# A change to a kernel

A Trainium2 kernel in raw Bass. Each change is traced through the code before it is run; then its result is given, and at the end why.

## The inputs

From the reference program:

~~~python
kernel_name = 'mk_flamingo_gated_d4_seqx_r4_1de105'
~~~

The reference program's inputs, by name, type and shape:

~~~text
x: float32 [16, 128, 256]
ctx_1024: float32 [16, 128, 256]
mask_Bx1xSxS2_ff1: float32 [16, 1, 128, 128]
g_xattn: float32 [4]
g_ffn: float32 [4]
L0_ffn_w_q: float32 [256, 512]
L0_ffn_w_k: float32 [256, 512]
L0_ffn_w_gate: float32 [256, 64]
L0_ffn_value_experts: float32 [8, 8, 256, 64]
L0_ffn_output_experts: float32 [8, 8, 64, 256]
L1_ffn_weight_q: int8 [256, 256]
L1_ffn_weight_scale: float32 [256]
L1_ffn_bias: float32 [256]
L2_xattn_Wq: float32 [256, 256]
L2_xattn_bq: float32 [256]
L2_xattn_Wk: float32 [256, 256]
L2_xattn_bk: float32 [256]
L2_xattn_Wv: float32 [256, 256]
L2_xattn_bv: float32 [256]
L2_xattn_Wp: float32 [256, 256]
L2_xattn_bp: float32 [256]
L2_xattn_r_w_bias: float32 [1, 1, 16, 16]
L2_xattn_r_r_bias: float32 [1, 1, 16, 16]
L2_xattn_Wo: float32 [256, 256]
L2_xattn_bo: float32 [256]
L2_ffn_U1: float32 [256, 64]
L2_ffn_V1: float32 [64, 1024]
L2_ffn_b1: float32 [1024]
L2_ffn_U2: float32 [1024, 64]
L2_ffn_V2: float32 [64, 256]
L2_ffn_b2: float32 [256]
L3_xattn_Wq: float32 [256, 256]
L3_xattn_bq: float32 [256]
L3_xattn_Wk: float32 [256, 256]
L3_xattn_bk: float32 [256]
L3_xattn_Wv: float32 [256, 256]
L3_xattn_bv: float32 [256]
L3_xattn_Wo: float32 [256, 256]
L3_xattn_bo: float32 [256]
L3_ffn_router: float32 [256, 8]
L3_ffn_experts_gate: float32 [8, 256, 128]
L3_ffn_experts_up: float32 [8, 256, 128]
L3_ffn_experts_down: float32 [8, 128, 256]
L3_ffn_shared_gate: float32 [256, 256]
L3_ffn_shared_up: float32 [256, 256]
L3_ffn_shared_down: float32 [256, 256]
~~~

## The kernel

This version passes the check below. Parts that the changes do not touch are left out, as marked.

~~~python
from contextlib import ExitStack
import math
import numpy as np
import concourse.bass as bass
from concourse import mybir
ALU = mybir.AluOpType
ACT = mybir.ActivationFunctionType
AX = mybir.AxisListType
F32 = mybir.dt.float32
F32R = mybir.dt.float32r
BF16 = mybir.dt.bfloat16
I32 = mybir.dt.int32
I8 = mybir.dt.int8
B = 16
S = 128
D = 256
DT = D // 128
H = 16
HD = D // H
# ... lines 20 to 24 left out
    base = (np.arange(0, HD, 2, dtype=f) + f(0.4 * HD)) / f(1.4 * HD)
# ... lines 26 to 29 left out
    sign = np.tile(np.array([-1.0, 1.0], f), half)
# ... lines 31 to 47 left out
def after(n):
    return n + PRIME
def loads(n, parity, transfers=1):
    return after(n * (8 * transfers) + (16 - 8 * parity) * transfers)
# ... lines 52 to 60 left out
    step(0, 0, tail=False)
# ... lines 62 to 70 left out
    step(B, 0, ahead=False, front=False, middle=False)
# ... lines 72 to 74 left out
    step(0, 0, tail=False)
# ... lines 76 to 88 left out
    step(B, 0, ahead=False, front=False, middle=False)
def in_four_phases(engine, step, chunk=lambda b, expert, kind: None):
    step(-1, 1, middle=False, tail=False, end=False)
    step(0, 0, tail=False, end=False)
    chunk(0, 0, 0)
    step(1, 1, end=False)
# ... lines 95 to 108 left out
    step(B, 0, ahead=False, front=False, middle=False)
# ... lines 110 to 119 left out
    step(0, 0, behind=False)
# ... lines 121 to 126 left out
    step(B, 0, front=False, main=False)
# ... lines 128 to 158 left out
def banks_in_order(ctx, nc, prefix, names):
    return {n: ctx.enter_context(nc.psum_tensor(f"{prefix}_{n}", [128, 512], F32)) for n in names}
class Kernel:
    def __init__(self, nc, ins, out):
        self.nc, self.ins, self.out = nc, ins, out
# ... lines 164 to 190 left out
        sb = lambda n, s: ctx.enter_context(nc.sbuf_tensor(f"{name}_{n}", s, F32))
        sem = lambda n: k.semaphore(ctx, f"{name}_{n}")
# ... lines 193 to 212 left out
def stage_retention(k, x_in, x_out, next_weights):
    nc = k.nc
    with ExitStack() as ctx:
        sb = lambda n, s, t=F32: ctx.enter_context(nc.sbuf_tensor("ret_" + n, s, t))
        ps = lambda n, s, t=F32: ctx.enter_context(nc.psum_tensor("ret_" + n, s, t))
        sem = lambda n: k.semaphore(ctx, "ret_" + n)
# ... lines 219 to 221 left out
        cT = [sb(f"cT{u}", [128, 2, DT, S]) for u in range(2)]
# ... lines 223 to 241 left out
        tables_in, decay_in = sem("tables_in"), sem("decay_in")
        x_loaded, cT_loaded, c_loaded, res_loaded = ([sem(f"{n}{u}") for u in range(2)] for n in (
# ... lines 244 to 251 left out
        with nc.Block() as block:
# ... lines 253 to 408 left out
            def _(pe):
                k.prime_share(pe, 3)
                def step(b, u, ahead=True, front=True, middle=True, tail=True, end=True):
# ... lines 412 to 420 left out
                    if middle:
# ... lines 422 to 424 left out
                        for half in range(2):
                            for r in range(4):
                                rows = slice(32 * r, 32 * r + 32)
# ... lines 428 to 450 left out
MH = 8
MD = 64
# ... lines 453 to 458 stand in the diff
        sb = lambda n, s, t=F32: ctx.enter_context(k.nc.sbuf_tensor("moa_" + n, s, t))
        self.ins = k.ins
# ... lines 461 to 471 left out
    def load_chunk(self, engine, staging, e, kind, loaded):
        if kind == 0:
            engine.dma_start(staging[0][:, :, :], self.ins["w_value"][:, bass.ds(e, 1), :].rearrange(
                "(t p) a n -> p t (a n)", p=128)).then_inc(loaded[0], 16)
        else:
            engine.dma_start(staging[1][:, :, :], self.ins["w_out"][:, bass.ds(e, 1), :, :].rearrange(
                "p a m n -> p (a m) n")).then_inc(loaded[1], 16)
# ... lines 479 to 514 stand in the diff
        nc = k.nc
        sb = lambda n, s: ctx.enter_context(nc.sbuf_tensor(f"dist_{n}", s, F32))
        sem = lambda n: k.semaphore(ctx, f"dist_{n}")
        self.k, self.xo, self.xo_ready, self.dist = k, xo, xo_ready, dist
        self.c, self.cT = [sb(f"c{u}", [128, D]) for u in range(2)], [sb(f"cT{u}", [128, DT, S]) for u in range(2)]
# ... lines 520 to 523 left out
        self.norms, self.raw, self.d2, self.root, self.floor, self.safe, self.quot = (
            sb(n, [128, S]) for n in ("norms", "raw", "d2", "root", "floor", "safe", "quot"))
# ... lines 526 to 528 left out
        self.c_loaded, self.d_stored = ([sem(f"{n}{u}") for u in range(2)] for n in ("c_loaded", "d_stored"))
        self.ones_set, self.yT_ps, self.yT_ready, self.aa_ready, self.products, self.square, self.root_ready = map(sem, (
            "ones_set", "yT_ps", "yT_ready", "aa_ready", "products", "square", "root_ready"))
        self.newton, self.d_ready, self.table_in = map(sem, ("newton", "d_ready", "table_in"))
# ... lines 533 to 540 stand in the diff
    def statistics(self, dve, n, v):
# ... lines 542 to 546 left out
    def transpose(self, pe, n):
        pe.wait_ge(self.ln.xn_ready, after(n + 1))
        for t in range(DT):
            last = pe.transpose(self.t_at[:, 128 * t:128 * t + 128], self.ln.xn[:, 128 * t:128 * t + 128], self.k.ident[:, :])
        last.then_inc(self.yT_ps, 1)
    def copy_transposed(self, act, n, v):
        act.wait_ge(self.c_loaded[v], loads(n, v, 2))
        act.wait_ge(self.square, after(n * 3))
        act.wait_ge(self.aa_ready, after(n))
        act.activation(self.csq[:, :], self.c[v][:, :], ACT.Square, accum_out=self.aa[:, v:v + 1]).then_inc(self.aa_ready, 1)
# ... lines 557 to 568 left out
    def squares(self, dve, n, v):
# ... lines 570 to 573 left out
        dve.scalar_tensor_tensor(self.raw[:, :], self.ab_at, -2.0, self.norms[:, :], ALU.mult, ALU.add).then_inc(self.square, 1)
        dve.wait_ge(self.square, after(n * 3 + 2))
        dve.wait_ge(self.d_ready, after(n))
        dve.tensor_scalar(self.d2[:, :], self.raw[:, :], 0.0, None, ALU.max).then_inc(self.square, 1)
    def take_root(self, act, n):
        act.wait_ge(self.square, after(n * 3 + 3))
        act.wait_ge(self.d_ready, after(n))
        act.activation(self.root[:, :], self.d2[:, :], ACT.Sqrt).then_inc(self.root_ready, 1)
        act.wait_ge(self.table_in, after(n))
        act.activation(self.table_pull[:, :], self.k.eps[:, :], ACT.Exp).then_inc(self.table_in, 1)
    def newton_step(self, dve, n, v):
        dve.wait_ge(self.root_ready, after(n + 1))
        dve.tensor_scalar(self.floor[:, :], self.root[:, :], self.TINY, None, ALU.max).then_inc(self.newton, 1)
        dve.wait_ge(self.newton, after(n * 3 + 1))
        dve.reciprocal(self.safe[:, :], self.floor[:, :]).then_inc(self.newton, 1)
        dve.wait_ge(self.newton, after(n * 3 + 2))
# ... lines 590 to 596 stand in the diff
    with ExitStack() as ctx:
        sb = lambda n, s, t=F32: ctx.enter_context(nc.sbuf_tensor("moa_" + n, s, t))
        ps = lambda n, s, t=F32: ctx.enter_context(nc.psum_tensor("moa_" + n, s, t))
        sem = lambda n: k.semaphore(ctx, "moa_" + n)
# ... lines 601 to 612 left out
        z_top, tied, key, key_top = sb("z_top", [128, MH]), sb("tied", [128, MH, E]), sb("key", [128, MH, E]), sb("key_top", [128, MH])
# ... lines 614 to 627 left out
        t_ps = ps("t_ps", [128, 512])
# ... lines 629 to 647 left out
        with nc.Block() as block:
# ... lines 649 to 810 left out
            def _(act):
                k.prime_share(act, 2)
                def step(b, u, front=True, main=True, behind=True):
                    nu = 1 - u
                    if main:
# ... lines 816 to 821 left out
                        for j in range(2):
                            act.wait_ge(max_ready, after(b * 2 + (j + 1)))
                            for m in range(4):
                                act.activation(prob[:, j, m], att[:, j, m], ACT.Exp, bias=nmax[:, j, m:m + 1],
                                               accum_out=total[:, j, m:m + 1]).then_inc(prob_ready, 1)
# ... lines 827 to 857 left out
            def _(pe):
# ... lines 859 to 865 left out
                def step(b, u, front=True, main=True, behind=True):
# ... lines 867 to 934 left out
                    if front:
# ... lines 936 to 938 left out
                        for m in range(4):
                            for j in range(2):
                                rows = slice(64 * j, 64 * j + 64)
# ... lines 942 to 948 left out
BIG = 1.0e30
# ... lines 950 to 952 left out
class ContextProjection:
    VD = HD + 1
    COLUMNS = H // 2 * VD
    def __init__(self, k, ctx, weights, projected):
        nc = k.nc
        sb = lambda n, s: ctx.enter_context(nc.sbuf_tensor(f"proj_{n}", s, F32))
        sem = lambda n: k.semaphore(ctx, f"proj_{n}")
        self.k, self.weights, self.projected = k, weights, projected
        self.cT = [sb(f"cT{u}", [128, DT, S]) for u in range(2)]
# ... lines 962 to 971 left out
        self.row_zeroed, self.setup, self.bias_set = map(sem, ("row_zeroed", "setup", "bias_set"))
# ... lines 973 to 1037 left out
def stage_warp(k, dist, costs, steps, path, context_weights, projected):
    nc = k.nc
    with ExitStack() as ctx:
        sb = lambda n, s, t=F32: ctx.enter_context(nc.sbuf_tensor("warp_" + n, s, t))
# ... lines 1042 to 1057 stand in the diff
        tables_in, bulk, entry_ready, entry_T, onehot_ready = map(sem, (
            "tables_in", "bulk", "entry_ready", "entry_T", "onehot_ready"))
        projection = ContextProjection(k, ctx, context_weights, projected)
        with ExitStack() as forward:
            sbf = lambda n, s, t=F32: forward.enter_context(nc.sbuf_tensor("warpf_" + n, s, t))
# ... lines 1063 to 1069 stand in the diff
                    for (t0, t1), landed in zip(LOADS, dist_in):
                        sp.dma_start(dd[:, t0:t1, :].rearrange("p t n -> p (t n)"),
                                     Wave.lanes(dist)[:, t0 * COLUMNS:t1 * COLUMNS]).then_inc(landed, 16)
# ... lines 1073 to 1115 stand in the diff
                def _(act):
                    k.prime_share(act, 2)
                    for n in range(2):
# ... lines 1119 to 1149 stand in the diff
                            dve.wait_ge(handed_on, after(first // ROWS))
                            for t in range(first, first + ROWS):
                                row(t)
                            if first + ROWS < T:
                                hand_on(first)
        with ExitStack() as bulk_ctx:
            sbb = lambda n, s, t=F32: bulk_ctx.enter_context(nc.sbuf_tensor("warpb_" + n, s, t))
            low = sbb("lowb", [128, B, S])
            go_left = sbb("go_left", [128, B * S + 8])
            stay, diag = sbb("stay", [128, B, S]), sbb("diag", [128, B, S])
            nxt = sbb("nxt", [128, B * S])
# ... lines 1161 to 1184 stand in the diff
                    dve.wait_ge(bulk, after(2))
                    dve.tensor_tensor(stay[:, :, :], cost[:, :, 0:S], low[:, :, :], ALU.is_ge).then_inc(bulk, 1)
                    dve.tensor_tensor(entered[:, :, :], iota_b, diag[:, :, :], ALU.subtract).then_inc(bulk, 1)
                    dve.wait_ge(bulk, after(4))
                    dve.tensor_tensor(masked[:, :, :], entered[:, :, :], stay[:, :, :], ALU.mult).then_inc(bulk, 1)
                    dve.wait_ge(bulk, after(5))
# ... lines 1191 to 1207 stand in the diff
                    dve.wait_ge(bulk, after(7))
                    dve.tensor_tensor_scan(path[:, ::-1], go_left[:, 1:B * S + 1][:, ::-1],
# ... lines 1210 to 1224 stand in the diff
    QMAX, QMIN, QEPS = 127.0, -128.0, 1e-6
# ... lines 1226 to 1232 stand in the diff
    w_scale, bias = sb("w_scale", [128, D]), sb("bias", [128, D])
# ... lines 1234 to 1242 left out
    with ExitStack() as banks:
        held = banks_in_order(banks, nc, "int8", ("of_next0", "of_next1", "of_next2", "of_next3", "of_next4", "e_ps", "t_ps", "a_ps"))
        e_ps, t_ps, a_ps = held["e_ps"], held["t_ps"], held["a_ps"]
    in_loaded = [sem(f"in_loaded{u}") for u in range(2)]
# ... lines 1247 to 1257 stand in the diff
                sp.wait_ge(xa_ready, after(b + 3))
                load(b + 4, u)
# ... lines 1260 to 1264 left out
        sp.dma_start(w_scale[:, :], k.ins["L1_ffn_weight_scale"].rearrange("(a n) -> a n", a=1).to_broadcast([128, D])).then_inc(weights_in, 16)
        sp.dma_start(bias[:, :], k.ins["L1_ffn_bias"].rearrange("(a n) -> a n", a=1).to_broadcast([128, D])).then_inc(weights_in, 16)
        load(1, 1)
        yield "setup"
# ... lines 1269 to 1274 stand in the diff
        pool.tensor_copy(w[:, :, :], w8[:, :, :].bitcast(I8)).then_inc(weights_cast, 1)
        def step(b, u, ahead=True, front=True, middle=True, tail=True):
            if ahead:
                ln.inverse_root(pool, b + 2)
            if middle:
                pool.wait_ge(xab_ready, after(b + 1))
                pool.wait_ge(scaled_ready, after(b + 1))
                pool.wait_ge(x_stored[u], stores(b, u))
                pool.tensor_tensor(xo[u][:, :], scaled[:, u, :], xab[:, u, :], ALU.add).then_inc(xo_ready, 1)
            if ahead:
                pool.wait_ge(xa_ready, after(b + 3))
                pool.wait_ge(xo_ready, after(b + 1))
                pool.tensor_tensor(xab[:, u, :], xa[:, u, :], gated_bias[:, :], ALU.add).then_inc(xab_ready, 1)
        pool.wait_ge(setup, after(3))
        step(-2, 0, front=False, middle=False, tail=False)
        yield from in_deep_phases(pool, step)
    def scalar(act):
        yield "setup"
        for w_later in later_weights:
            w_later.load(act)
        act.wait_ge(setup, after(3))
        def step(b, u, ahead=True, front=True, middle=True, tail=True):
            if front:
                act.wait_ge(qT_ps, after(b + 2))
                act.wait_ge(acc_done, after(b + 1))
                act.activation(qT[:, :, :], t_ps[:, 0:D].rearrange("p (t s) -> p t s", s=S), ACT.Identity,
                               bias=minus_round[:, :]).then_inc(qT_ready, 1)
        yield from in_deep_phases(act, step)
    def vector(dve):
        def step(b, u, ahead=True, front=True, middle=True, tail=True):
            nu = 1 - u
            n = b + 1
# ... lines 1307 to 1313 stand in the diff
                                         ALU.mult, ALU.add).then_inc(xa_ready, 1)
            if front:
                dve.wait_ge(ln.xn_ready, after(n + 1))
                dve.tensor_reduce(amax[:, :], ln.xn[:, :], AX.X, ALU.max, apply_absolute_value=True).then_inc(step_done, 1)
# ... lines 1318 to 1320 left out
            if front:
                dve.wait_ge(step_done, after(n * 5 + 1))
                dve.tensor_scalar(scale[:, nu:nu + 1], amax[:, :], QEPS, 1.0 / QMAX, ALU.max, ALU.mult).then_inc(step_done, 1)
            if middle:
                dve.wait_ge(acc_done, after(b + 1))
                dve.wait_ge(xo_ready, after(b - 1))
                dve.scalar_tensor_tensor(scaled[:, u, :], a_ps[:, 0:D], scale[:, u:u + 1], scaled_weight[:, :],
                                         ALU.mult, ALU.mult).then_inc(scaled_ready, 1)
            if front:
# ... lines 1330 to 1332 left out
                dve.tensor_scalar(shifted[:, :], ln.xn[:, :], inv[:, :], ROUND, ALU.mult, ALU.add).then_inc(step_done, 1)
# ... lines 1334 to 1338 left out
        dve.tensor_scalar(scaled_weight[:, :], w_scale[:, :], k.gates[:, 5:6], None, ALU.mult).then_inc(setup, 1)
        dve.tensor_scalar(gated_bias[:, :], bias[:, :], k.gates[:, 5:6], None, ALU.mult).then_inc(setup, 1)
        step(-2, 0, front=False, middle=False, tail=False)
# ... lines 1342 to 1350 stand in the diff
                expand(b + 3, nu)
            if front:
                pe.wait_ge(step_done, after(b * 5 + 10))
                pe.wait_ge(qT_ready, after(b + 1))
                for t in range(DT):
                    last = pe.transpose(t_ps[:, 128 * t:128 * t + 128], clipped[:, 128 * t:128 * t + 128], k.ident[:, :])
# ... lines 1357 to 1359 left out
                for t in range(DT):
# ... lines 1361 to 1366 stand in the diff
        yield from in_deep_phases(pe, step)
# ... lines 1368 to 1379 left out
    return np.ascontiguousarray(np.concatenate([np.sin(st), np.cos(st)], axis=-1).astype(f).T)
class AttentionWeights:
    def __init__(self, k, ctx, layer, relative, side):
        sb = lambda n, s: ctx.enter_context(k.nc.sbuf_tensor(f"{layer}_{n}", s, F32, side=side))
        self.ins, self.layer, self.relative = k.ins, layer, relative
# ... lines 1385 to 1393 left out
    def load(self, engine):
        w = lambda n: self.ins[f"{self.layer}_xattn_{n}"]
        column = lambda a: a.rearrange("(t p) -> p t", p=128)
# ... lines 1397 to 1411 left out
def stage_attention(k, ctx, before, x_in, x_out, layer, gate, relative, weights, projected, bounce=None):
    nc = k.nc
    SCALE = 1.0 / math.sqrt(HD)
    VD = HD + 1
    HALF = H // 2
    WIDE = 128
    PLANE = S * (S + 1)
    sb = lambda n, s, t=F32: ctx.enter_context(nc.sbuf_tensor(f"{layer}_{n}", s, t))
    sem = lambda n: k.semaphore(ctx, f"{layer}_{n}")
# ... lines 1421 to 1439 left out
    if relative:
        zero = sb("zero", [128, 1])
        mask = [sb(f"mask{u}", [128, S]) for u in range(2)]
        wp, sinT, bp, rw, rr = weights.wp, weights.sinT, weights.bp, weights.rw, weights.rr
# ... lines 1444 to 1468 left out
    column = lambda h: h % HALF * VD
    parity = lambda n: [sem(f"{n}{u}") for u in range(2)]
    x_loaded, res_loaded, x_stored = map(parity, ("x_loaded", "res_loaded", "x_stored"))
    setup, pe_ps = sem("setup"), sem("pe_ps")
# ... lines 1473 to 1521 left out
        def step(b, u, ahead=True, front=True, middle=True, tail=True):
# ... lines 1523 to 1570 left out
        def step(b, u, ahead=True, front=True, middle=True, tail=True):
# ... lines 1572 to 1626 left out
        def step_relative(b, u, ahead=True, front=True, middle=True, tail=True):
# ... lines 1628 to 1682 left out
        def step_plain(b, u, ahead=True, front=True, middle=True, tail=True):
# ... lines 1684 to 1709 left out
        step = step_relative if relative else step_plain
# ... lines 1711 to 1772 left out
        def step_relative(b, u, ahead=True, front=True, middle=True, tail=True):
# ... lines 1774 to 1797 left out
        def step_plain(b, u, ahead=True, front=True, middle=True, tail=True):
# ... lines 1799 to 1831 left out
        step = step_relative if relative else step_plain
# ... lines 1833 to 1906 left out
        def step_relative(b, u, ahead=True, front=True, middle=True, tail=True):
# ... lines 1908 to 1940 left out
        def step_plain(b, u, ahead=True, front=True, middle=True, tail=True):
# ... lines 1942 to 1971 left out
        step = step_relative if relative else step_plain
# ... lines 1973 to 1999 left out
        sb = lambda n, s: ctx.enter_context(k.nc.sbuf_tensor("lr_" + n, s, F32))
        self.ins = k.ins
# ... lines 2002 to 2016 left out
    sb = lambda n, s, t=F32: ctx.enter_context(nc.sbuf_tensor("lr_" + n, s, t))
    sem = lambda n: k.semaphore(ctx, "lr_" + n)
# ... lines 2019 to 2028 left out
    t_ps, p_ps, q_ps, o_ps = (held[n] for n in ("t_ps", "p_ps", "q_ps", "o_ps"))
    h_ps = [held[f"h_ps{j}"][:, :].rearrange("p (m s) -> p m s", s=S) for j in range(2)]
    x_loaded, res_loaded, x_stored = ([sem(f"{n}{u}") for u in range(2)] for n in ("x_loaded", "res_loaded", "x_stored"))
    ones_set, xT_ps, xT_ready, p_done, p_ready, h_done, h_ready, q_done, q_ready, out_done, xo_ready = map(sem, (
        "ones_set", "xT_ps", "xT_ready", "p_done", "p_ready", "h_done", "h_ready", "q_done", "q_ready", "out_done", "xo_ready"))
# ... lines 2034 to 2046 left out
        def step(b, u, ahead=True, front=True, middle=True, tail=True):
# ... lines 2048 to 2079 left out
        def step(b, u, ahead=True, front=True, middle=True, tail=True):
# ... lines 2081 to 2119 left out
        def step(b, u, ahead=True, front=True, middle=True, tail=True):
# ... lines 2121 to 2171 left out
        self.ins = k.ins
# ... lines 2173 to 2180 left out
        sb = lambda n, s, t=F32: ctx.enter_context(k.nc.sbuf_tensor("mix_" + n, s, t))
# ... lines 2182 to 2213 left out
def stage_mixture_ffn(k, ctx, before, x_in, x_out, weights):
    nc = k.nc
    sb = lambda n, s, t=F32: ctx.enter_context(nc.sbuf_tensor("mix_" + n, s, t))
    sem = lambda n: k.semaphore(ctx, "mix_" + n)
# ... lines 2218 to 2228 left out
    first, both, coef = sb("first", [128, E]), sb("both", [128, E]), sb("coef", [128, E])
# ... lines 2230 to 2234 left out
    t_ps, o_ps = held["t_ps"], held["o_ps"]
# ... lines 2236 to 2238 left out
    iota_in, table_in = sem("iota_in"), sem("table_in")
    in_loaded = [sem(f"in_loaded{u}") for u in range(2)]
# ... lines 2241 to 2321 left out
        def step(b, u, front=True, main=True):
# ... lines 2323 to 2360 left out
        def step(b, u, front=True, main=True):
# ... lines 2362 to 2392 left out
        def step(b, u, front=True, main=True):
# ... lines 2394 to 2445 left out
def build(nc, ins, out):
    k = Kernel(nc, ins, out)
    with ExitStack() as ctx:
        sb = lambda n, s, t=F32: ctx.enter_context(nc.sbuf_tensor(n, s, t))
        sem = lambda n: ctx.enter_context(nc.semaphore(n))
        k.ident = sb("ident", [128, 128])
# ... lines 2452 to 2457 left out
        def scratch(name, shape):
            return nc.dram_tensor(name, shape, F32).ap()
        def x_after(n):
            return out if n == LAYERS - 1 else scratch(f"x_after_{n}", (B, S, D))
        x = x_after(0)
        with ExitStack() as switch_ctx:
            switch_weights = SwitchWeights(k, switch_ctx)
            stage_retention(k, ins["x"], x, switch_weights)
# ... lines 2466 to 2472 stand in the diff
        L3_weights, L2_weights = AttentionWeights(k, ctx, "L3", False, "left"), AttentionWeights(k, early, "L2", True, "right")
        x, x_in = x_after(3), x
        costs = scratch("costs", (B, S, S))
        steps, path = scratch("steps", (B, S, S)), early.enter_context(nc.sbuf_tensor("path", [128, B * S], F32, side="right"))
# ... lines 2477 to 2501 left out
def kernel(**inputs):
# ... lines 2503 to 2507 left out
    arrays = {n: _np.ascontiguousarray(a) for n, a in inputs.items()}
    cT = _np.ascontiguousarray(_np.swapaxes(arrays["ctx_1024"], 1, 2))
# ... lines 2510 to 2512 left out
    arrays.update(c_q_rot=q_rot, c_k_rot=k_rot, c_decay=decay, c_ident=_np.eye(128, dtype=_np.float32),
                  c_pair_mask=pair_masks())
    arrays["w_value"] = _np.ascontiguousarray(arrays.pop("L0_ffn_value_experts").transpose(2, 0, 1, 3).reshape(D, E, HK))
    arrays["w_out"] = _np.ascontiguousarray(
        arrays.pop("L0_ffn_output_experts").reshape(E, HK // 128, 128, D).transpose(2, 0, 1, 3))
    arrays["c_causal"] = _np.where(_np.arange(S)[None, :] > _np.arange(S)[:, None], MASKED, 0.0).astype(_np.float32)
# ... lines 2519 to 2526 stand in the diff
    ins = {n: nc.dram_tensor(f"in_{n}_dram", a.shape, _mybir.dt.from_np(a.dtype), kind="ExternalInput").ap()
           for n, a in arrays.items()}
# ... lines 2529 to 2532 left out
~~~

## The check

Each version is built for the chip and then run in the instruction-level simulator with its race detector on. The run must end, and the outputs must be finite and agree with the reference within bounds. A version can fail by a data race, a semaphore race, a deadlock, NaN or inf, wrong values, a read of memory that it has not written, or a refusal by the build. The simulator fills memory that was never written with NaN and refuses most reads of bytes that still belong to an earlier tile.

## Change 1, to the kernel above

~~~diff
--- before.py
+++ after.py
@@ -453,6 +453,15 @@
 E = 8
 HK = MH * MD
 MASKED = -1.0e30
+def wave_edges():
+    leftmost = np.arange(128)[:, None] % Wave.BLOCKS == 0
+    return np.concatenate([np.where(leftmost, 0.0, BIG), np.where(leftmost, BIG, 0.0)], axis=1).astype(np.float32)
+def meeting_tables():
+    f, column = np.float32, np.arange(S)[None, :]
+    batch, lower = np.arange(2 * B)[:, None] // 2, np.arange(2 * B)[:, None] % 2
+    return np.concatenate([batch * S + column, np.where(lower, column + 1, S - column), np.where(lower, 1, -1),
+                           np.where(lower, batch * S - 1, batch * S + S), 1 - lower, lower,
+                           batch == np.arange(B)[None, :]], axis=1).astype(f)
 class SwitchWeights:
     LOADED = 16 * 5
     def __init__(self, k, ctx):
@@ -479,36 +488,32 @@
     def chunk_parts(self, e, kind):
         return [w[:, bass.ds(e, 1), :, :].rearrange("p a m n -> p (a m) n") for w in (self.out_parts if kind else self.value_parts)]
 class Wave:
-    LANES, BLOCKS, ROWS, COLUMNS = 8, 7, 4, 19
-    T = S + ROWS * (BLOCKS - 1)
+    LANES, BLOCKS, ROWS, COLUMNS, HALF = 8, 4, 4, 32, S // 2
+    T = HALF + ROWS * (BLOCKS - 1)
     LANE = T * COLUMNS
-    LAST = S - COLUMNS * (BLOCKS - 1)
-    @classmethod
-    def width(cls, block):
-        return cls.COLUMNS if block < cls.BLOCKS - 1 else cls.LAST
+    SKEWED = (T + ROWS) * COLUMNS
+    SIZE = B * LANES * LANE + BLOCKS * ROWS * COLUMNS
+    MARGIN = ROWS * (BLOCKS - 1) * COLUMNS
+    CLEARED = 16 * (2 * (BLOCKS - 1))
     @classmethod
     def store_rows(cls, engine, dist, b, d, stored):
-        full = cls.BLOCKS - 1
-        skewed = (cls.T + cls.ROWS) * cls.COLUMNS
-        first = b * (cls.LANES * cls.LANE)
-        engine.dma_start(dist[bass.ds(first, full * skewed)].rearrange("(k t j) -> t k j", k=full, j=cls.COLUMNS)[0:S],
-                         d[:, 0:full * cls.COLUMNS].rearrange("p (k j) -> p k j", k=full)).then_inc(stored, 16)
-        engine.dma_start(dist[bass.ds(first + full * skewed, S * cls.COLUMNS)].rearrange("(t j) -> t j", j=cls.COLUMNS)[:, 0:cls.LAST],
-                         d[:, full * cls.COLUMNS:S]).then_inc(stored, 16)
+        for h in range(2):
+            first = b * (cls.LANES * cls.LANE) + h * cls.BLOCKS * cls.LANE
+            engine.dma_start(dist[bass.ds(first, cls.BLOCKS * cls.SKEWED)].rearrange(
+                "(k t j) -> t k j", k=cls.BLOCKS, j=cls.COLUMNS)[0:cls.HALF],
+                             d[h * cls.HALF:(h + 1) * cls.HALF, :].rearrange("p (k j) -> p k j", k=cls.BLOCKS)).then_inc(stored, 16)
     @classmethod
     def lanes(cls, dist):
-        return dist.rearrange("(p n) -> p n", n=cls.LANE)
-    CLEARED = 16 * (2 * (BLOCKS - 1))
+        return dist[0:B * cls.LANES * cls.LANE].rearrange("(p n) -> p n", n=cls.LANE)
     @classmethod
     def clear_margins(cls, engine, dist, zeros, cleared):
-        lanes = dist.rearrange("(b k n) -> b k n", k=cls.LANES, n=cls.LANE)
-        for k in range(cls.BLOCKS - 1):
-            before, behind = cls.ROWS * k, cls.T - S - cls.ROWS * k
-            for first, rows in ((0, before), (before + S, behind)):
+        lanes = dist[0:B * cls.LANES * cls.LANE].rearrange("(b k n) -> b k n", k=cls.BLOCKS, n=cls.LANE)
+        for k in range(cls.BLOCKS):
+            before, behind = cls.ROWS * k, cls.T - cls.HALF - cls.ROWS * k
+            for first, rows in ((0, before), (before + cls.HALF, behind)):
                 if rows:
                     engine.dma_start(lanes[:, k, first * cls.COLUMNS:(first + rows) * cls.COLUMNS],
                                      zeros[:, 0:rows * cls.COLUMNS]).then_inc(cleared, 16)
-        engine.dma_start(lanes[:, cls.BLOCKS - 1:cls.LANES, :].rearrange("b k n -> b (k n)"), zeros).then_inc(cleared, 16)
 class Distances:
     TINY = 1.0e-30
     def __init__(self, k, ctx, xo, xo_ready, bank, dist):
@@ -533,8 +538,8 @@
         self.margins_cleared = sem("margins_cleared")
     def load(self, sp, n, v):
         sp.wait_ge(self.products, after(n - 1))
-        sp.dma_start(self.c[v][:, :], self.k.ins["ctx_1024"][n]).then_inc(self.c_loaded[v], 16)
-        sp.dma_start(self.cT[v][:, :, :], self.k.ins["ctxT_pairs"][n, 0].rearrange("(t p) s -> p t s", p=128)).then_inc(self.c_loaded[v], 16)
+        sp.dma_start(self.c[v][:, :], self.k.ins["ctx_halves"][n]).then_inc(self.c_loaded[v], 16)
+        sp.dma_start(self.cT[v][:, :, :], self.k.ins["ctxT_halves"][n].rearrange("(t p) s -> p t s", p=128)).then_inc(self.c_loaded[v], 16)
     def store(self, sp, n, v):
         sp.wait_ge(self.d_ready, after(n + 1))
         Wave.store_rows(sp, self.dist, n, self.d[v], self.d_stored[v])
@@ -590,7 +595,9 @@
         dve.tensor_tensor(self.quot[:, :], self.d2[:, :], self.safe[:, :], ALU.mult).then_inc(self.newton, 1)
         dve.wait_ge(self.newton, after(n * 3 + 3))
         dve.wait_ge(self.d_stored[v], after(n * 16 - 16 * v))
-        dve.tensor_tensor(self.d[v][:, :], self.quot[:, :], self.root[:, :], ALU.add).then_inc(self.d_ready, 1)
+        upper, lower = slice(0, Wave.HALF), slice(Wave.HALF, S)
+        dve.tensor_tensor(self.d[v][upper, :], self.quot[upper, :], self.root[upper, :], ALU.add)
+        dve.tensor_tensor(self.d[v][lower, :][:, ::-1], self.quot[lower, :], self.root[lower, :], ALU.add).then_inc(self.d_ready, 1)
 def stage_switch_attention(k, x_in, x_out, weights, chosen, dist):
     nc = k.nc
     TOP = 17.33
@@ -1042,16 +1049,25 @@
         ps = lambda n, s, t=F32: ctx.enter_context(nc.psum_tensor("warp_" + n, s, t))
         sem = lambda n: k.semaphore(ctx, "warp_" + n)
         W = S + 1
-        entry = sb("entry", [128, S])
-        iota_all, lane_iota = sb("iota_all", [128, B * S]), sb("lane_iota", [B, S])
+        HALF, PATHS = Wave.HALF, 2 * B
+        entry, spread = sb("entry", [PATHS, HALF]), sb("spread", [PATHS, 2, HALF])
+        own, other = sb("own", [PATHS, S]), sb("other", [PATHS, S + 1])
+        near, both, least = sb("near", [PATHS, S]), sb("both", [PATHS, S]), sb("least", [PATHS, 1])
+        matched, best = sb("matched", [PATHS, S]), sb("best", [PATHS, 1])
+        iota_all, meet = sb("iota_all", [128, B * S]), sb("meet", [PATHS, 2 * S + 4 + B])
+        lane_iota, key, sign, base = meet[:, 0:S], meet[:, S:2 * S], meet[:, 2 * S:2 * S + 1], meet[:, 2 * S + 1:2 * S + 2]
+        halves, pairs = meet[:, 2 * S + 2:2 * S + 4], meet[:, 2 * S + 4:]
         t_ps = ps("t_ps", [128, 512])
-        iota_in, start_in, big_set, zero_set, edge_set, row_min, row_ready, handed_on = map(sem, (
-            "iota_in", "start_in", "big_set", "zero_set", "edge_set", "row_min", "row_ready", "handed_on"))
+        iota_in, start_in, big_set, edge_set, row_min, row_ready, edge_ready, handed_on = map(sem, (
+            "iota_in", "start_in", "big_set", "edge_set", "row_min", "row_ready", "edge_ready", "handed_on"))
+        meet_in, meet_step, spread_ready = sem("meet_in"), sem("meet_step"), sem("spread_ready")
         cost, above = sb("cost", [128, B, W]), sb("above", [128, B, W])
         T, COLUMNS, ROWS = Wave.T, Wave.COLUMNS, Wave.ROWS
         LOADS = ((0, 8), (8, 40), (40, T))
-        COSTS = ((0, 64), (64, 112), (112, S))
-        STEPS = ((112, S), (64, 112), (0, 64))
+        COSTS = ((0, 32), (32, 56), (56, HALF))
+        STEPS = ((56, HALF), (32, 56), (0, 32))
+        EARLY = 5
+        by_path = lambda table: table.rearrange("b (h i) j -> (b h) i j", h=2)
         dist_in, costs_out = ([sem(f"{n}{j}") for j in range(len(blocks))] for n, blocks in (("dist_in", LOADS), ("costs_out", COSTS)))
         steps_out, steps_in = ([sem(f"{n}{j}") for j in range(len(STEPS))] for n in ("steps_out", "steps_in"))
         left_ready = sem("left_ready")
@@ -1063,7 +1079,7 @@
             dd = sbf("dd", [128, T, COLUMNS])
             rr = sbf("rr", [128, T + 1, COLUMNS + 1])
             low = [sbf(f"low{j}", [128, COLUMNS]) for j in range(2)]
-            start = sbf("start", [128, 1])
+            start, edge = sbf("start", [128, 2]), sbf("edge", [128, ROWS])
             with nc.Block() as block:
                 @block.sync
                 def _(sp):
@@ -1073,43 +1089,48 @@
                         if t0 == 0:
                             sp.dma_start(start[:, :], k.ins["c_wave"]).then_inc(start_in, 16)
                     sp.dma_start(iota_all[:, :], k.ins["c_iota_all"]).then_inc(iota_in, 16)
-                    sp.dma_start(lane_iota[:, :], k.ins["c_iota_all"][0].rearrange("(b j) -> b j", j=S)).then_inc(iota_in, 16)
-                    sp.wait_ge(edge_set, after(3))
+                    sp.dma_start(meet[:, :], k.ins["c_meet"]).then_inc(iota_in, 16)
+                    sp.wait_ge(edge_set, after(5))
                     def write(c, j):
                         (r0, r1), t0 = COSTS[c], COSTS[c][0] + ROWS * j
-                        first, width = j * COLUMNS, Wave.width(j)
+                        first = j * COLUMNS
                         sp.wait_ge(row_ready, after(t0 + r1 - r0))
-                        sp.dma_start(costs[:, r0:r1, first:first + width],
-                                     rr[j::Wave.LANES, t0 + 1:t0 + r1 - r0 + 1, 1:width + 1]).then_inc(costs_out[c], 16)
+                        sp.dma_start(by_path(costs)[:, r0:r1, first:first + COLUMNS],
+                                     rr[j::Wave.BLOCKS, t0 + 1:t0 + r1 - r0 + 1, 1:COLUMNS + 1]).then_inc(costs_out[c], 16)
                     def read(c):
                         r0, r1 = COSTS[c]
                         sp.wait_ge(costs_out[c], after(16 * Wave.BLOCKS))
-                        sp.dma_start(cost[r0:r1, :, 1:W], costs[:, r0:r1, :].rearrange("b i j -> i b j")).then_inc(tables_in, 16)
-                        first = max(r0, 1)
-                        sp.dma_start(above[first:r1, :, 1:W],
-                                     costs[:, first - 1:r1 - 1, :].rearrange("b i j -> i b j")).then_inc(tables_in, 16)
+                        for h in range(2):
+                            r, e, first = HALF * h + r0, HALF * h + r1, HALF * h + max(r0, 1)
+                            sp.dma_start(cost[r:e, :, 1:W], costs[:, r:e, :].rearrange("b i j -> i b j")).then_inc(tables_in, 16)
+                            sp.dma_start(above[first:e, :, 1:W],
+                                         costs[:, first - 1:e - 1, :].rearrange("b i j -> i b j")).then_inc(tables_in, 16)
                     for j in range(Wave.BLOCKS):
                         write(0, j)
                     read(0)
-                    for j in range(4):
+                    for j in range(3):
                         write(1, j)
-                    for j in range(3):
-                        write(1, j + 4)
-                        write(2, j)
+                    write(2, 0)
+                    write(1, 3)
+                    write(2, 1)
+                    write(2, 2)
+                    read(1)
                     write(2, 3)
-                    read(1)
-                    for j in range(4, Wave.BLOCKS):
-                        write(2, j)
                     read(2)
-                    sp.wait_ge(tables_in, after(32 * len(COSTS)))
+                    sp.dma_start(own[:, :], by_path(costs)[:, HALF - 1, :]).then_inc(meet_in, 16)
+                    sp.dma_start(other[0::2, 1:S + 1], costs[:, S - 1, :]).then_inc(meet_in, 16)
+                    sp.dma_start(other[1::2, 1:S + 1], costs[:, HALF - 1, :]).then_inc(meet_in, 16)
+                    sp.wait_ge(tables_in, after(64 * len(COSTS)))
+                    sp.wait_ge(meet_in, after(48))
                 @block.gpsimd
                 def _(pool):
                     k.prime_share(pool, 0)
                     pool.memset(rr[:, 0:ROWS + 1, :], BIG).then_inc(big_set, 1)
-                    pool.memset(entry[:, :], 0.0).then_inc(zero_set, 1)
                     pool.memset(cost[:, :, 0:1], BIG).then_inc(edge_set, 1)
                     pool.memset(above[:, :, 0:1], BIG).then_inc(edge_set, 1)
                     pool.memset(above[0:1, :, 1:W], BIG).then_inc(edge_set, 1)
+                    pool.memset(above[HALF:HALF + 1, :, 1:W], BIG).then_inc(edge_set, 1)
+                    pool.memset(other[:, 0:1], BIG).then_inc(edge_set, 1)
                     projection.constants(pool)
                     projection.biases(pool)
                 @block.scalar
@@ -1119,31 +1140,31 @@
                         projection.load(act, n, n)
                     for w in context_weights:
                         w.load(act)
-                    for n in range(B // 2):
+                    for n in range(EARLY):
                         projection.store(act, n, n % 2)
                 @block.tensor
                 def _(pe):
                     k.prime_share(pe, 3)
-                    for n in range(B // 2):
+                    for n in range(EARLY):
                         projection.project(pe, n, n % 2)
                 @block.vector
                 def _(dve):
                     k.prime_share(dve, 1)
                     dve.wait_ge(big_set, after(1))
-                    dve.wait_ge(zero_set, after(1))
                     dve.wait_ge(start_in, after(16))
-                    FROM = [lane - 1 if lane % Wave.LANES else lane + Wave.LANES - 1 for lane in range(32)]
-                    FROM[Wave.LANES - 1::Wave.LANES] = range(Wave.LANES - 1, 32, Wave.LANES)
+                    FROM = [lane - 1 if lane % Wave.BLOCKS else lane for lane in range(32)]
                     def row(t):
                         dve.wait_ge(row_ready, after(t))
                         dve.tensor_tensor(low[t % 2][:, :], rr[:, t, 1:COLUMNS + 1], rr[:, t, 0:COLUMNS], ALU.min).then_inc(row_min, 1)
                         dve.wait_ge(row_min, after(t + 1))
-                        before = start[:, :] if t == 0 else rr[:, t + 1, 0:1]
+                        before = start[:, 0:1] if t == 0 else rr[:, t + 1, 0:1]
                         dve.tensor_tensor_scan(rr[:, t + 1, 1:COLUMNS + 1], low[t % 2][:, :], dd[:, t, :], before,
                                                ALU.min, ALU.add).then_inc(row_ready, 1)
                     def hand_on(t):
                         dve.wait_ge(row_ready, after(t + ROWS))
-                        dve.stream_shuffle(rr[:, t + ROWS + 1:t + 2 * ROWS + 1, 0], rr[:, t + 1:t + ROWS + 1, COLUMNS], FROM).then_inc(handed_on, 1)
+                        dve.stream_shuffle(edge[:, :], rr[:, t + 1:t + ROWS + 1, COLUMNS], FROM).then_inc(edge_ready, 1)
+                        dve.wait_ge(edge_ready, after(t // ROWS + 1))
+                        dve.tensor_scalar(rr[:, t + ROWS + 1:t + 2 * ROWS + 1, 0], edge[:, :], start[:, 1:2], None, ALU.max).then_inc(handed_on, 1)
                     for (t0, t1), landed in zip(LOADS, dist_in):
                         dve.wait_ge(landed, after(16))
                         for first in range(t0, t1, ROWS):
@@ -1161,24 +1182,26 @@
             iota_b = iota_all[:, :].rearrange("p (b j) -> p b j", j=S)
             entered, masked = sbb("entered", [128, B, S]), sbb("masked", [128, B, S])
             leftv = go_left[:, 0:B * S].rearrange("p (b j) -> p b j", j=S)
-            chase = sbb("chase", [B, S, S])
-            hit = sbb("hit", [B, S])
+            chase = sbb("chase", [PATHS, HALF, S])
+            hit = sbb("hit", [PATHS, S])
             with nc.Block() as block:
                 @block.sync
                 def _(sp):
                     sp.wait_ge(bulk, after(6))
                     for (r0, r1), written in zip(STEPS, steps_out):
-                        sp.dma_start(steps[:, r0:r1, :].rearrange("b i j -> i b j"),
-                                     nxt[r0:r1, :].rearrange("p (b j) -> p b j", j=S)).then_inc(written, 16)
+                        for h in range(2):
+                            r, e = HALF * h + r0, HALF * h + r1
+                            sp.dma_start(steps[:, r:e, :].rearrange("b i j -> i b j"),
+                                         nxt[r:e, :].rearrange("p (b j) -> p b j", j=S)).then_inc(written, 16)
                     for (r0, r1), written, landed in zip(STEPS, steps_out, steps_in):
-                        sp.wait_ge(written, after(16))
-                        sp.dma_start(chase[:, r0:r1, :], steps[:, r0:r1, :]).then_inc(landed, 16)
+                        sp.wait_ge(written, after(32))
+                        sp.dma_start(chase[:, r0:r1, :], by_path(steps)[:, r0:r1, :]).then_inc(landed, 16)
                     for landed in steps_in:
                         sp.wait_ge(landed, after(16))
                 @block.vector
                 def _(dve):
                     dve.memset(go_left[:, B * S:B * S + 8], 0.0)
-                    dve.wait_ge(tables_in, after(32 * len(COSTS)))
+                    dve.wait_ge(tables_in, after(64 * len(COSTS)))
                     dve.wait_ge(iota_in, after(32))
                     dve.tensor_tensor(diag[:, :, :], above[:, :, 0:S], above[:, :, 1:W], ALU.is_le).then_inc(bulk, 1)
                     dve.tensor_tensor(low[:, :, :], above[:, :, 1:W], above[:, :, 0:S], ALU.min).then_inc(bulk, 1)
@@ -1191,17 +1214,29 @@
                     flat = masked[:, :, :].rearrange("p b j -> p (b j)")
                     dve.tensor_tensor_scan(nxt[:, :], flat, flat, 0.0, ALU.max, ALU.max).then_inc(bulk, 1)
                     dve.tensor_tensor(leftv, cost[:, :, 0:S], low[:, :, :], ALU.is_lt).then_inc(left_ready, 1)
-                    dve.tensor_copy(entry[0:B, S - 1:S], lane_iota[:, S - 1:S]).then_inc(entry_ready, 1)
-                    iota_row = lane_iota[:, :]
-                    def lookup(n):
-                        dve.wait_ge(entry_ready, after(n))
-                        dve.scalar_tensor_tensor(hit[:, :], iota_row, entry[0:B, S - n:S - n + 1], chase[:, S - n, :],
-                                                 ALU.is_equal, ALU.mult,
-                                                 accum_out=entry[0:B, S - n - 1:S - n]).then_inc(entry_ready, 1)
+                    dve.wait_ge(meet_in, after(48))
+                    dve.tensor_tensor(near[:, :], other[:, 1:S + 1][:, ::-1], other[:, 0:S][:, ::-1], ALU.min).then_inc(meet_step, 1)
+                    dve.wait_ge(meet_step, after(1))
+                    dve.tensor_tensor(both[:, :], own[:, :], near[:, :], ALU.add).then_inc(meet_step, 1)
+                    dve.wait_ge(meet_step, after(2))
+                    dve.tensor_reduce(least[:, :], both[:, :], AX.X, ALU.min).then_inc(meet_step, 1)
+                    dve.wait_ge(meet_step, after(3))
+                    dve.scalar_tensor_tensor(matched[:, :], both[:, :], least[:, :], key, ALU.is_equal, ALU.mult).then_inc(meet_step, 1)
+                    dve.wait_ge(meet_step, after(4))
+                    dve.tensor_reduce(best[:, :], matched[:, :], AX.X, ALU.max).then_inc(meet_step, 1)
+                    dve.wait_ge(meet_step, after(5))
+                    dve.tensor_scalar(entry[:, HALF - 1:HALF], best[:, :], sign, base, ALU.mult, ALU.add).then_inc(entry_ready, 1)
+                    def lookup(t):
+                        dve.wait_ge(entry_ready, after(HALF - t))
+                        dve.scalar_tensor_tensor(hit[:, :], lane_iota, entry[:, t:t + 1], chase[:, t, :], ALU.is_equal, ALU.mult,
+                                                 accum_out=entry[:, t - 1:t]).then_inc(entry_ready, 1)
                     for (r0, r1), landed in zip(STEPS, steps_in):
                         dve.wait_ge(landed, after(16))
-                        for i in range(r1 - 1, max(r0, 1) - 1, -1):
-                            lookup(S - i)
+                        for t in range(r1 - 1, max(r0, 1) - 1, -1):
+                            lookup(t)
+                    dve.wait_ge(entry_ready, after(HALF))
+                    dve.tensor_tensor(spread[:, :, :], entry[:, :].unsqueeze(1).to_broadcast([PATHS, 2, HALF]),
+                                      halves.unsqueeze(2).to_broadcast([PATHS, 2, HALF]), ALU.mult).then_inc(spread_ready, 1)
                     dve.wait_ge(entry_T, after(1))
                     dve.wait_ge(left_ready, after(1))
                     dve.tensor_tensor(entered[:, :, :], iota_b, t_ps[:, 0:B].unsqueeze(2).to_broadcast([128, B, S]), ALU.is_equal).then_inc(bulk, 1)
@@ -1210,15 +1245,16 @@
                                            entered[:, :, :].rearrange("p b j -> p (b j)")[:, ::-1], 0.0, ALU.mult, ALU.add).then_inc(bulk, 1)
                 @block.scalar
                 def _(act):
-                    for n in range(B // 2, B):
+                    for n in range(EARLY, B):
                         projection.store(act, n, n % 2)
                     projection.finish(act)
                 @block.tensor
                 def _(pe):
-                    for n in range(B // 2, B):
+                    for n in range(EARLY, B):
                         projection.project(pe, n, n % 2)
-                    pe.wait_ge(entry_ready, after(S))
-                    pe.transpose(t_ps[:, 0:128], entry[:, :], k.ident[:, :]).then_inc(entry_T, 1)
+                    pe.wait_ge(iota_in, after(32))
+                    pe.wait_ge(spread_ready, after(1))
+                    pe.matmul(t_ps[:, 0:B], spread[:, :, :].rearrange("p h t -> p (h t)"), pairs, start=True, stop=True).then_inc(entry_T, 1)
 def stage_align_int8(k, ctx, x_in, path, x_out, later_weights):
     nc = k.nc
     ROUND = 1.5 * 2.0 ** 23
@@ -1226,7 +1262,7 @@
     sb = lambda n, s, t=F32: ctx.enter_context(nc.sbuf_tensor("int8_" + n, s, t))
     sem = lambda n: k.semaphore(ctx, "int8_" + n)
     x = [sb(f"x{u}", [128, D]) for u in range(2)]
-    c = [sb(f"c{u}", [128, D]) for u in range(2)]
+    c = [sb(f"c{u}", [128, 2, D]) for u in range(2)]
     p = [sb(f"p{u}", [128, S]) for u in range(2)]
     xo = [sb(f"xo{u}", [128, D]) for u in range(2)]
     w8, w = sb("w8", [128, DT, D // 4], I32), sb("w", [128, DT, D], BF16)
@@ -1247,11 +1283,13 @@
     x_stored = [sem(f"x_stored{u}") for u in range(2)]
     weights_in, weights_cast, expanded, xa_ready, step_done, qT_ps, qT_ready, acc_done, scaled_ready, xo_ready = map(sem, (
         "weights_in", "weights_cast", "expanded", "xa_ready", "step_done", "qT_ps", "qT_ready", "acc_done", "scaled_ready", "xo_ready"))
-    xab_ready, setup = sem("xab_ready"), sem("setup")
+    xab_ready, setup, c_zeroed = sem("xab_ready"), sem("setup"), sem("c_zeroed")
     def sync(sp):
         def load(n, v):
             sp.dma_start(x[v][:, :], x_in[n]).then_inc(in_loaded[v], 16)
-            sp.dma_start(c[v][:, :], k.ins["ctx_1024"][n]).then_inc(in_loaded[v], 16)
+            for h in range(2):
+                rows = slice(Wave.HALF * h, Wave.HALF * (h + 1))
+                sp.dma_start(c[v][rows, h, :], k.ins["ctx_halves"][n, rows, :]).then_inc(in_loaded[v], 16)
             sp.dma_start(p[v][:, :], path[:, bass.ds(n * S, S)]).then_inc(in_loaded[v], 16)
         def step(b, u, ahead=True, front=True, middle=True, tail=True):
             if ahead and (not isinstance(b, int) or b + 4 < B):
@@ -1269,6 +1307,9 @@
         step(-2, 0, front=False, middle=False, tail=False)
         yield from in_deep_phases(sp, step)
     def gpsimd(pool):
+        for v in range(2):
+            pool.memset(c[v][0:Wave.HALF, 1, :], 0.0).then_inc(c_zeroed, 1)
+            pool.memset(c[v][Wave.HALF:S, 0, :], 0.0).then_inc(c_zeroed, 1)
         yield "setup"
         pool.memset(minus_round[:, :], -ROUND).then_inc(setup, 1)
         pool.wait_ge(weights_in, after(48))
@@ -1307,7 +1348,7 @@
             if front:
                 ln.normalize(dve, n, xa[:, nu, :])
             if ahead:
-                dve.wait_ge(in_loaded[u], loads(b + 2, u, 3))
+                dve.wait_ge(in_loaded[u], loads(b + 2, u, 4))
                 dve.wait_ge(expanded, after(b + 3))
                 dve.wait_ge(xab_ready, after(b + 1))
                 dve.scalar_tensor_tensor(xa[:, u, :], e_ps[:, 0:D], k.gates[:, 1:2], x[u][:, :],
@@ -1342,9 +1383,10 @@
         yield from in_deep_phases(dve, step)
     def tensor(pe):
         def expand(n, v):
-            pe.wait_ge(in_loaded[v], loads(n, v, 3))
+            pe.wait_ge(in_loaded[v], loads(n, v, 4))
             pe.wait_ge(xa_ready, after(n))
-            pe.matmul(e_ps[:, 0:D], p[v][:, :], c[v][:, :], start=True, stop=True).then_inc(expanded, 1)
+            pe.matmul(e_ps[:, 0:D], p[v][:, :], c[v][:, 0, :], start=True, stop=False)
+            pe.matmul(e_ps[:, 0:D], p[v][:, ::-1], c[v][:, 1, :], start=False, stop=True).then_inc(expanded, 1)
         def step(b, u, ahead=True, front=True, middle=True, tail=True):
             nu = 1 - u
             if ahead and (not isinstance(b, int) or b + 3 < B):
@@ -1361,6 +1403,7 @@
                     last = pe.matmul(a_ps[:, 0:D], qT[:, t, :], w[:, t, :], start=(t == 0), stop=(t == DT - 1))
                 last.then_inc(acc_done, 1)
         yield "setup"
+        pe.wait_ge(c_zeroed, after(4))
         expand(0, 0)
         step(-2, 0, front=False, middle=False, tail=False)
         pe.wait_ge(weights_cast, after(1))
@@ -2466,7 +2509,7 @@
             k.clear_semaphores()
             x, x_in = x_after(1), x
             chosen = [nc.dram_tensor(f"chosen{u}", (2, E * 4, S), BF16).ap() for u in range(2)]
-            dist = scratch("dist", (B * Wave.LANES * Wave.LANE,))
+            dist = scratch("dist", (Wave.SIZE,))
             stage_switch_attention(k, x_in, x, switch_weights, chosen, dist)
             k.clear_semaphores()
         early = ctx.enter_context(ExitStack())
@@ -2519,8 +2562,11 @@
     arrays["c_rank"] = _np.broadcast_to(_np.arange(E, 0, -1).astype(_np.float32), (128, MH, E)).copy()
     arrays["w_int8T"] = _np.ascontiguousarray(arrays.pop("L1_ffn_weight_q").T).view(_np.int32)
     arrays["c_iota"] = _np.broadcast_to(_np.arange(S, dtype=_np.float32), (128, S)).copy()
-    arrays["c_zeros"] = _np.zeros((B, (Wave.LANES - Wave.BLOCKS + 1) * Wave.LANE), _np.float32)
-    arrays["c_wave"] = _np.where(_np.arange(128)[:, None] % Wave.LANES == 0, 0.0, BIG).astype(_np.float32)
+    arrays["c_zeros"] = _np.zeros((2 * B, Wave.MARGIN), _np.float32)
+    arrays["c_wave"] = wave_edges()
+    arrays["c_meet"] = meeting_tables()
+    arrays["ctx_halves"] = _np.concatenate([arrays["ctx_1024"][:, :S // 2], arrays["ctx_1024"][:, :S // 2 - 1:-1]], axis=1)
+    arrays["ctxT_halves"] = _np.ascontiguousarray(_np.swapaxes(arrays["ctx_halves"], 1, 2))
     arrays["c_iota_all"] = _np.broadcast_to(_np.arange(B * S, dtype=_np.float32), (128, B * S)).copy()
     arrays["c_sinT"] = sinusoid_reversed_T()
     feed = {f"in_{n}_dram": a for n, a in arrays.items()}
~~~

### Trace

1. Hunks in order.
- `wave_edges`, `meeting_tables`: host tables [128,2] and [32, 2S+4+B].
- `Wave`: 4 blocks of 32 columns, HALF 64, new `SIZE`, `store_rows`, `clear_margins`.
- `Distances.load`: reads `ctx_halves`, `ctxT_halves`. `newton_step`: `d[v]` written by two DVE instructions.
- Warp setup: `entry`, `spread`, `own`, `other`, `meet` and others; semaphores `edge_ready`, `meet_in`, `meet_step`, `spread_ready`; new COSTS, STEPS, EARLY.
- Forward block: `start` [128,2], `edge`, SP writes and reads, five edge memsets, `hand_on` through `edge`.
- Backward block: `chase` [32,64,128], halved step transfers, meeting arithmetic, 63 lookups, matmul into `t_ps`.
- int8: `c` [128,2,D], four transfers per load, `c_zeroed`, two matmuls into `e_ps`.
- `build`, `kernel`: sizes and feeds.

2. Wave constants. T = 64+12 = 76, LANE = 76*32 = 2432, SKEWED = 80*32 = 2560, SIZE = 16*8*2432 + 512 = 311808. The last store has b=15, h=1: first = 15*19456 + 9728 = 301568, and 301568 + 4*2560 = 311808, exactly in bounds. Row t of block k lands at k*2560 + 32t = k*2432 + (t+4k)*32, which is lane k, wave row t+4k. Each call still makes two DMAs of 16, so `after(n * 16 - 16 * v)` on `d_stored` holds (n=2, v=0: 32).

3. Are all lane bytes written before `dd` reads them? With k=4 the rearrange gives 32 paths. Block 0 clears rows 64..75, block 1 clears 0..3 and 68..75, block 2 clears 0..7 and 72..75, block 3 clears 0..11. That is six DMAs, and CLEARED = 16*6. Largest width is 12*32 = 384 = MARGIN, and `c_zeros` is (32, 384). Stores fill rows 4k..4k+63. The 512 words of tail lie outside `lanes`. No hole.

4. Distances. `[:, :S // 2 - 1:-1]` yields rows 127..64, so partition 64+r is context 127-r. The lower write goes through `[:, ::-1]`, so both axes are reversed there. Only the second write increments `d_ready`; is the upper one covered? The Trainium skill's VectorE page says an instruction whose output start quadrant differs from the last one is held until every earlier Vector instruction has finished. The second output starts at partition 64 against 0, so it is held; and in any case it is the later compute instruction of the same engine, so its completion covers the first. Inputs share quadrant 2. The `d_stored` wait precedes both.

5. Forward wave. Memset gives rr rows 0..4 = BIG. t=0: leftmost lanes start from 0, others from BIG. Leftmost later rows take column 0 = max(edge, BIG) = BIG. Block 1 at t=4 reads `rr[:, 5, 0:1]`, handed from block 0's rr row 1 column 32: matrix row 0, correct. Its margin rows t<4 stay BIG+0. FROM maps lane to lane-1 inside groups of four, within 32. First=4 waits `handed_on` 1; `hand_on(0)` waits `row_ready` 4, then `edge_ready` 1; the last `hand_on(68)` waits `edge_ready` 18 and writes rr rows 73..76 of 77. Overwriting `edge` comes after the next rows, which waited on `handed_on`. Closed.

6. SP. `write(0, j)` waits 32+4j rows; `write(2, 3)` waits 64+12 = 76, the last row. Source `rr[j::4]` has 32 partitions b*8+h*4+j; `by_path(costs)` is (b h). Each `costs_out` reaches 64. `read` issues four DMAs of 16: total 192 = 64*3, the value both consumers wait for. For c=0 the `above` reads start at rows 1 and 65; rows 0 and 64 come from the memsets. At c=1, row 31 is needed: `read(0)` already waited for it on SP. `edge_set` gets five increments and `after(5)`.

7. Meeting. `own` is row 63 of each path's own table. `other[0::2]` is costs row 127, `other[1::2]` row 63, column 0 BIG. near[j] = min(other[128-j], other[127-j]) = min(C[127-j], C[126-j]), i.e. staying or stepping one column across the seam; j=127 reaches `other[0]`, set by memset. 3 DMAs give 48. Could the halves choose disagreeing cells in a tie? Rounded addition is monotone, so both find the same least. Upper key S-j picks the smallest j, lower key j'+1 the largest j', hence again the smallest j; the smallest ends of minimal pairs form a pair themselves. Upper entry: -(S-j)+batch*S+S = batch*S+j. Lower: (j'+1)+batch*S-1. Correct. Could the altered summation order flip a near tie against the reference? Nothing printed bounds this; some risk remains.

8. Lookups. t=63 waits 1 and writes column 62; t=32 waits 32; t=1 waits 63 and writes column 0. With the initial write that is 64 increments, matching `after(HALF)`. Row 64's `above` is BIG, so `is_lt` goes left until column 0, where BIG<BIG stops it. `steps_out` receives two DMAs and waits 32. `chase` is read only after its own `landed`.

9. Transfer to partitions. spread[2b+g, h, t] = entry*(h==g). The matmul gives out[64h+t, b] = entry[2b+h, t], an integer below 2048 plus zeros. K=32, M=128, N=16 fit one bank. PE waits `iota_in` 32 for `pairs` and `spread_ready`. All 64 entry columns are written, so no NaN enters. The ops after `near` through the initial `entry` write each wait on `meet_step`.

10. Projection split. EARLY=5 is used for both PE and ACT, and the second block takes 5..15 on both; slots use n % 2 explicitly. The bodies are left out; the split itself drops and repeats no index.

11. int8. Loads: x, two halves of c, p = 64 per load. `loads(0,0,4)` = 64, `loads(1,1,4)` = 32+32 = 64, `loads(2,0,4)` = 128. Is unwritten `c` read? DMA writes rows 0..63 of plane 0 and 64..127 of plane 1; four memsets write the complements, disjoint, and PE waits `c_zeroed` 4 before `expand(0, 0)`. The memsets stand before `yield "setup"`, as SP's increments do; the runner is left out. Later loads touch only the loaded quarters.

12. Matmul. `p[v][:, ::-1]` is a stationary operand with a negative free step. The Trainium skill's TensorE page lists column steps from -1023 as within the range for fast weight load, so negative steps are expressible; that mode itself excludes fp32. Reversed columns restore j for the lower half, whose plane holds context 127-r. start=True then start=False on the same columns accumulates, and nothing else writes `e_ps` between.

13. Space. Warp: `chase` shrinks 65536 to 32768 bytes and `dd`, `rr` shrink too. int8 grows 2 KiB; its total cannot be formed. Semaphores grow by three in warp, one in int8; the count of others is left out.

14. Forecast. No fault was met. The riskiest new accesses are the zeroed quarters of `c`, closed by `pe.wait_ge(c_zeroed, after(4))`, and the two-part write of `d[v]`, closed by the increment on its second, later write. Residual risks are hidden space, the unseen runner and near ties. The version is expected to pass.

Verdict before the run: it passes the check (chance of passing: 83 in 100).

### Result

The version was refused by the build.

~~~text
AssertionError: matmul: the stationary operand (lhsT) lowers to [[128, 128], [-1, 128]], whose free dimension has a negative step; the compiler back end reads the stationary operand back to front, so lhsT cannot be reversed (the compiler back end: "RHS AP cannot have negative stride")
  line 158, in _: follow(pe, [stage.tensor for stage in stages])
  line 136, in follow: for mark in running[which]:
  line 1407, in tensor: expand(0, 0)
  line 1389, in expand: pe.matmul(e_ps[:, 0:D], p[v][:, ::-1], c[v][:, 1, :], start=False, stop=True).then_inc(expanded, 1)
~~~

## Trying a fix

The message says that the stationary operand of the second matmul in `expand`, `p[v][:, ::-1]`, lowers to `[[128, 128], [-1, 128]]`, and that a stationary operand may not have a negative free step. The change set this off: the backtrack leaves column 127-j of partitions 64 to 127 of `path` for query j, and this slice was to restore j. Trace step 12 took the step for legal. A repair can mirror those columns before PE reads them. The end of the backward block suits: the scan can write `masked`, which the scan into `nxt` has finished reading once `bulk` reaches 7. Then 0:HALF is copied straight into `path` and HALF:S with columns reversed inside each batch. Both matmuls then take `p[v]` forwards, and no load count changes. No other printed stationary operand is reversed.

~~~diff
--- before.py
+++ after.py
@@ -1242,6 +1242,9 @@
                     dve.tensor_tensor(entered[:, :, :], iota_b, t_ps[:, 0:B].unsqueeze(2).to_broadcast([128, B, S]), ALU.is_equal).then_inc(bulk, 1)
                     dve.wait_ge(bulk, after(7))
-                    dve.tensor_tensor_scan(path[:, ::-1], go_left[:, 1:B * S + 1][:, ::-1],
+                    dve.tensor_tensor_scan(flat[:, ::-1], go_left[:, 1:B * S + 1][:, ::-1],
                                            entered[:, :, :].rearrange("p b j -> p (b j)")[:, ::-1], 0.0, ALU.mult, ALU.add).then_inc(bulk, 1)
+                    dve.wait_ge(bulk, after(8))
+                    dve.tensor_copy(path[0:HALF, :], flat[0:HALF, :]).then_inc(bulk, 1)
+                    dve.tensor_copy(path[HALF:S, :].rearrange("p (b j) -> p b j", j=S), masked[HALF:S, :, ::-1]).then_inc(bulk, 1)
                 @block.scalar
                 def _(act):
@@ -1387,5 +1390,5 @@
             pe.wait_ge(xa_ready, after(n))
             pe.matmul(e_ps[:, 0:D], p[v][:, :], c[v][:, 0, :], start=True, stop=False)
-            pe.matmul(e_ps[:, 0:D], p[v][:, ::-1], c[v][:, 1, :], start=False, stop=True).then_inc(expanded, 1)
+            pe.matmul(e_ps[:, 0:D], p[v][:, :], c[v][:, 1, :], start=False, stop=True).then_inc(expanded, 1)
         def step(b, u, ahead=True, front=True, middle=True, tail=True):
             nu = 1 - u
~~~

PE now reads `p[v]` with a positive step, and each lower row carries its original column j. The scan is the eighth increment of `bulk`, so `after(8)` orders the copies behind it; the only other printed waiter needs 6. No space is added. The refusal came while the program was being built, so a space total, a race or a value fault further on may still be hidden. Those outweigh the risk of the copies' views. Chance of passing: 82 in 100.

The patched version failed with a data race.

~~~text
RaceCondition: Serialization hazard (Pool instruction with Q7 core 4 writing SBUF partitions 64-79 then Pool instruction with Q7 core 0 writing SBUF partitions 64-79): the earlier instruction is Pool instruction #173 and engine Pool is only synchronized with Pool instructions through #170 when the current instruction issues; two Q7 cores both reading, or both writing, the same 16 SBUF partitions at the same time can corrupt data and hang the Pool engine (seen on trn2 hardware). Make the Pool engine wait for the earlier instruction's completion before it issues the current one.
Earlier instruction:
I-4473 :  PL Memset out=[dt.float32@warp_above_set:[[2064, 128], [129, 16]]] mode=Const constant=1900671690  update:S[warp_edge_set]++1
Current instruction:
[cut]
~~~

### A second try, on top of the first

The first try's fault is gone: the build passes, and a hazard that it hid now shows. Pool #173 is the memset of `above[:, :, 0:1]` over 128 partitions, so Q7 core 4 writes 64-79. The current instruction is cut from the message. The printed Pool code gives the added memset of `above[HALF:HALF + 1, :, 1:W]`: its cores are counted from partition 64, so core 0 writes there with no wait between. The memsets of `rr` and `cost` stand unfinished alike. Waits on `big_set` and on three counts of `edge_set` are due before it, and one on five behind it, since the left-out `projection.constants` likely spans all partitions. The int8 stage repeats the slip: the memsets of `c[v][Wave.HALF:S, 0, :]` put cores 0 to 3 on 64 to 127, and `minus_round` follows with cores 4 to 7.

~~~diff
--- before.py
+++ after.py
@@ -1130,6 +1130,9 @@
                     pool.memset(above[:, :, 0:1], BIG).then_inc(edge_set, 1)
                     pool.memset(above[0:1, :, 1:W], BIG).then_inc(edge_set, 1)
+                    pool.wait_ge(big_set, after(1))
+                    pool.wait_ge(edge_set, after(3))
                     pool.memset(above[HALF:HALF + 1, :, 1:W], BIG).then_inc(edge_set, 1)
                     pool.memset(other[:, 0:1], BIG).then_inc(edge_set, 1)
+                    pool.wait_ge(edge_set, after(5))
                     projection.constants(pool)
                     projection.biases(pool)
@@ -1314,4 +1317,5 @@
             pool.memset(c[v][0:Wave.HALF, 1, :], 0.0).then_inc(c_zeroed, 1)
             pool.memset(c[v][Wave.HALF:S, 0, :], 0.0).then_inc(c_zeroed, 1)
+        pool.wait_ge(c_zeroed, after(4))
         yield "setup"
         pool.memset(minus_round[:, :], -ROUND).then_inc(setup, 1)
~~~

Every full-height Pool memset finishes before core 0 touches partition 64, and that row finishes before `projection.constants`. The int8 wait closes the same crossing before `minus_round`. Each wait counts only increments that Pool issued before it, so none should deadlock, provided that the left-out priming precedes them. No space or count changes. Left-out Pool code ahead of the `c` memsets, and any later fault hidden so far, remain the risk. Chance of passing: 77 in 100.

The patched version passed the check.

The run confirms that forward `p[v]` with mirrored lower rows gives right values, and that the Pool waits suffice; the patched version was not run on a chip. It cures both faults for the check. The first waits give up overlap between Pool memsets; the one on five `edge_set` counts guesses at the left-out `projection.constants`. No run tested the `c_zeroed` wait alone, and that `minus_round` reaches partitions 64 and up rests on its left-out declaration. The two planes of `c` and their memsets are now needless and could go.

## Why change 1 failed

The first rule comes from the build's message: a stationary operand may not step backwards in its free dimension. Before the change `expand` held one matmul with `p[v][:, :]`. The Trainium skill's TensorE page gives its range of negative column steps as a constraint of fast weight load, which excludes fp32.

The second rule came up only in a run: two Q7 cores may not both read, or both write, the same 16 partitions at once, and a Pool instruction's cores are counted from its operand's start partition. The Trainium skill's GPSIMD page adds that consecutive Pool instructions are no barrier between cores. Before the change the printed memsets of the forward block all started at partition 0, `above[0:1, :, 1:W]` included, so each group of 16 partitions kept its own core and no wait was needed. The memset at partition `HALF` broke that.

On a chip. The build refuses this version, so no program exists and nothing reaches a chip.

The trace in hindsight. Step 12 went wrong. It reached the right operand, then closed it with "so negative steps are expressible", although it admits that "that mode itself excludes fp32" and `p` is allocated with `F32`. A constraint of one mode was taken as a licence outside it. The other reversed views that the change adds to engine instructions are VectorE operands; only `p[v][:, ::-1]` is on the stationary side of a matmul.

The second fault passed through steps 6 and 11. Step 6 counts the five increments of `edge_set` for SP, and step 11 calls the memsets of `c` "disjoint". Both look at the bytes and at the waiting engine. Neither asks which Q7 core serves the partitions when an operand starts at 64, nor what Pool has in flight next to it, though step 1 lists "five edge memsets". The sizes, wave rows, load totals and entry counts in steps 2, 3, 5, 8 and 11 hold.

Step 14 repeats both misses: it says "No fault was met", and its risks include neither the reversed operand nor Pool against itself.

To carry over. When a change puts a reversed view into a matmul, check which operand it is: this builder refuses a negative free step on lhsT, and a range stated for fast weight load permits nothing for fp32. When a Pool instruction starts at another partition than its neighbours, count the Q7 cores from that start and put a completion wait wherever two cores could both read, or both write, the same 16 partitions at once, even if the bytes are disjoint.
